# A change to a kernel

A Trainium2 kernel in raw Bass. Each change is traced through the code before it is run; then its result is given, and at the end why.

## The inputs

The reference program's inputs, by name, type and shape:

~~~text
x: float32 [16, 512, 128]
adj: int32 [16, 512, 512]
L0_gnn_weight: float32 [3, 128, 128]
L0_gnn_w_ih: float32 [384, 128]
L0_gnn_w_hh: float32 [384, 128]
L0_gnn_b_ih: float32 [384]
L0_gnn_b_hh: float32 [384]
L0_ffn_gamma: float32 [128]
L0_ffn_beta: float32 [128]
L0_ffn_Wr: float32 [128, 8]
L0_ffn_br: float32 [8]
L0_ffn_W1: float32 [8, 128, 256]
L0_ffn_b1: float32 [8, 256]
L0_ffn_W2: float32 [8, 256, 128]
L0_ffn_b2: float32 [8, 128]
L1_gnn_W: float32 [128, 128]
L1_gnn_a: float32 [256]
L1_ffn_W_fx: float32 [128, 512]
L1_ffn_b_fx: float32 [512]
L1_ffn_W_x: float32 [128, 512]
L1_ffn_b_x: float32 [512]
L1_ffn_W_slice: float32 [64, 64]
L1_ffn_b_slice: float32 [64]
L1_ffn_W_q: float32 [64, 64]
L1_ffn_W_k: float32 [64, 64]
L1_ffn_W_v: float32 [64, 64]
L1_ffn_W_out: float32 [512, 128]
L1_ffn_b_out: float32 [128]
L1_ffn_temperature: float32 [1, 8, 1, 1]
L2_gnn_W_msg: float32 [128, 128]
L2_gnn_W_upd: float32 [128, 128]
L2_gnn_bias: float32 [128]
L2_ffn_W_in: float32 [128, 644]
L2_ffn_conv_w: float32 [384, 4]
L2_ffn_conv_b: float32 [384]
L2_ffn_dt_bias: float32 [4]
L2_ffn_A_log: float32 [4]
L2_ffn_D: float32 [4]
L2_ffn_norm_w: float32 [256]
L2_ffn_W_out: float32 [256, 128]
L2_ffn_W_lin: float32 [128, 128]
L2_ffn_b_lin: float32 [128]
L3_gnn_Wq0: float32 [128, 128]
L3_gnn_bq0: float32 [128]
L3_gnn_Wk0: float32 [128, 128]
L3_gnn_bk0: float32 [128]
L3_gnn_Wv0: float32 [128, 128]
L3_gnn_bv0: float32 [128]
L3_gnn_Wq1: float32 [256, 128]
L3_gnn_bq1: float32 [128]
L3_gnn_Wk1: float32 [256, 128]
L3_gnn_bk1: float32 [128]
L3_gnn_Wv1: float32 [256, 128]
L3_gnn_bv1: float32 [128]
L3_gnn_Wout: float32 [384, 128]
L3_gnn_bout: float32 [128]
L3_ffn_attention_mask: float32 [8, 1, 1, 2048]
L3_ffn_wr: float32 [128, 1]
L3_ffn_br: float32 [1]
L3_ffn_w1: float32 [128, 512]
L3_ffn_b1: float32 [512]
L3_ffn_w2: float32 [512, 128]
L3_ffn_b2: float32 [128]
~~~

## The kernel

This version passes the check below. Parts that the changes do not touch are left out, as marked.

~~~python
from contextlib import ExitStack
import concourse.bass as bass
import numpy as np
from concourse import mybir
F32 = mybir.dt.float32
BF16 = mybir.dt.bfloat16
I32 = mybir.dt.int32
ALU = mybir.AluOpType
ACT = mybir.ActivationFunctionType
AX = mybir.AxisListType.X
P = 128
LANES = 2
D = 128
N = 512
T = N // P
EPS = 1e-5
GNN0_STEPS = 3
EXPERTS, EXPERT_H = 8, 256
# ... lines 19 to 22 left out
SH, SG, SD = 8, 64, 64
PAIRS = SH // 2
MH, MD, MS = 4, 64, 64
MI = MH * MD
TAPS = 4
AH, AD = 4, 32
FH = 512
KEPT = N // 2 - 1
BIG = 2.0 ** 60
SCRATCH = 9216
# ... lines 33 to 65 left out
class Steps:
    def __init__(self, eng, sem):
        self.eng, self.sem, self.n = eng, sem, 0
# ... lines 69 to 71 left out
    def wait(self):
        self.eng.wait_ge(self.sem, self.n)
def nth(k, b, steps=None, lag=0):
    if b == 0:
        return k + 1 + max(0, k - lag)
    return k + 1 + (k + 1 if lag == 0 else min(steps, k + lag + 1))
# ... lines 78 to 93 left out
def build(nc, x, adj, weights, raw, out):
# ... lines 95 to 103 left out
    with ctx:
        def sb(name, shape, dt=F32):
            return ctx.enter_context(nc.sbuf_tensor(name, shape, dt))
        def sem(name):
# ... lines 108 to 114 stand in the diff
        minus_half = sb("minus_half", [P, T])
        XIN = [sb(f"x_in{b}", [P, T, D]) for b in range(LANES)]
        XLN = [sb(f"x_in_ln{b}", [P, T, D]) for b in range(LANES)]
        X = [sb(f"x{b}", [P, T, D]) for b in range(LANES)]
        XN = [sb(f"xn{b}", [P, T, 132]) for b in range(LANES)]
        XT = [sb(f"xT{b}", [P, N]) for b in range(LANES)]
        ADJ = [sb(f"adj{b}", [P, T, N], I32) for b in range(LANES)]
        AF = [sb(f"adjf{b}", [P, T, N]) for b in range(LANES)]
        NM = [sb(f"nomask{b}", [P, T, N], BF16) for b in range(LANES)]
        stats = [sb(f"stats{b}", [P, T, 6]) for b in range(LANES)]
        mv = [sb(f"mv{b}", [P, T, 2]) for b in range(LANES)]
        ve = [sb(f"ve{b}", [P, T]) for b in range(LANES)]
        rstd = [sb(f"rstd{b}", [P, T]) for b in range(LANES)]
        SC = [sb(f"scratch{b}", [P, SCRATCH]) for b in range(LANES)]
        PS = [[ctx.enter_context(nc.psum_tensor(f"ps{b}_{i}", [P, 512], F32)) for i in range(4)] for b in range(LANES)]
        def W(name, rows=P):
            a, n = w_at[name]
            return weights_sb[0:rows, a:a + n]
        def R(name, rows=P):
            a, n = raw_at[name]
            return SC[0][0:rows, a:a + n]
        def M(name, rows=P):
            a, n = made_at[name]
            return made_sb[0:rows, a:a + n]
        def cut(b, at, n, rows=P):
            return SC[b][0:rows, at:at + n]
        def ps(b, i, n=512, rows=P, at=0):
            return PS[b][i][0:rows, at:at + n]
        def tile(t, n=P):
            return slice(t * n, (t + 1) * n)
# ... lines 145 to 148 left out
        ident = W("ident")
# ... lines 150 to 158 left out
        PAD = TAPS - 1
        CW = N + PAD + 1
# ... lines 161 to 168 stand in the diff
        mid_order = in_turn(MID_STEPS, MID_LAGS)
        loaded, first_loaded, first_x_loaded = sem("weights_loaded"), sem("first_loaded"), sem("first_x_loaded")
        prep_pe, prep_dve, prep_act = sem("prep_pe"), sem("prep_dve"), sem("prep_act")
        x_step, x_root = sem("first_x_step"), sem("first_x_root")
        with nc.Block() as block:
            @block.sync
            def _(sp):
                for b in lanes:
                    sp.dma_start(XIN[b][:, :, :], x_rows[b]).then_inc(first_x_loaded, 16)
                sp.dma_start(SC[0][:, 0:raw_cols], raw).then_inc(loaded, 16)
                sp.dma_start(weights_sb[:, :], weights).then_inc(loaded, 16)
                for b in lanes:
                    sp.dma_start(ADJ[b][:, :, :], adj_rows[b]).then_inc(first_loaded, 16)
                sp.wait_ge(first_loaded, 16 * LANES)
# ... lines 183 to 199 left out
            def _(v):
                v.memset(minus_half[:, :], -0.5)
                v.wait_ge(first_x_loaded, 16 * LANES)
# ... lines 203 to 207 left out
                for b in lanes:
# ... lines 209 to 212 left out
                for b in lanes:
                    last = v.tensor_scalar(ve[b][:, :], mv[b][:, :, 1], EPS, None, ALU.add)
                last.then_inc(x_step, 1)
                v.wait_ge(x_root, LANES)
                for b in lanes:
                    for t in range(T):
                        v.tensor_scalar(XLN[b][:, t, :], XIN[b][:, t, :], mv[b][:, t, 0:1], rstd[b][:, t:t + 1], ALU.subtract, ALU.mult)
# ... lines 220 to 226 stand in the diff
                v.reciprocal(M("f1_rtemp"), M("f1_rtemp")).then_inc(prep_dve, 1)
                for q in ("g3_wq0", "g3_wq1", "g3_bq0", "g3_bq1"):
                    v.tensor_scalar(M(q), R(q), AD ** -0.5, None, ALU.mult)
                v.wait_ge(prep_pe, 1)
                for k, bank in enumerate((ps(1, 2, 3 * D), ps(1, 3, 3 * D), ps(0, 0, 3 * D, P, D))):
                    v.tensor_copy(M("g0_wgi")[:, tile(k, 3 * D)], bank)
                v.tensor_copy(M("g1_wa1"), ps(0, 0, 1).to_broadcast([P, P]))
                v.tensor_copy(M("g1_wa2"), ps(0, 0, 1, P, 1).to_broadcast([P, P]))
                v.tensor_scalar(M("f1_wqk", SD), ps(0, 0, SD, SD, 64), SD ** -0.5, None, ALU.mult)
                for k in range(2):
                    v.tensor_scalar(M("f2_wol")[:, tile(k)], ps(0, 3, D, P, k * D), R("f2_normw")[:, k:k + 1], None, ALU.mult)
                    v.tensor_copy(M("f1_wvo", SD)[:, tile(k, 512)], ps(1, k, 512, SD))
                v.wait_ge(prep_dve, 2)
                rtemp = spread(M("f1_rtemp"), 2, [P, SH, SG])
                v.tensor_tensor(M("f1_ws").rearrange("p (h g) -> p h g", h=SH), ps(0, 1).rearrange("p (h g) -> p h g", h=SH),
                                rtemp, ALU.mult)
                bias = cut(1, 0, SH * SG)
# ... lines 244 to 251 left out
                for k in range(3):
                    v.tensor_copy(part_bf[:, :], bias).then_inc(prep_dve, 1)
# ... lines 254 to 256 left out
                    v.tensor_tensor(bias, bias, part_bf[:, :], ALU.subtract).then_inc(prep_dve, 1)
# ... lines 258 to 266 left out
            def _(act):
                act.wait_ge(loaded, 32)
                act.activation(M("f2_nega"), R("f2_alog"), ACT.Exp).then_inc(prep_act, 1)
        names = [
# ... lines 271 to 276 left out
            "wh_psum", "wh_ready", "f_ready", "z1_psum", "z1_ready", "u1_ready", "p1_ready", "p1T_psum", "p1T_ready",
# ... lines 278 to 280 left out
            "tv_psum", "tv_ready", "sc_psum", "sc_shifted", "sc_exp", "eT_psum", "eT_ready", "u_psum", "us_ready", "so_psum", "bout_added",
            "adjf_ready", "h2_psum", "h2_ready", "upd_psum", "msg_psum",
# ... lines 283 to 289 stand in the diff
        s = {name: sem(name) for name in names}
        first_sem, last_sem = s[names[0]].num, s[names[-1]].num
        assert last_sem - first_sem == len(names) - 1
        def weights_T(b, h):
# ... lines 294 to 301 stand in the diff
        rounds = graphs // LANES
        with nc.Fori(0, rounds) as i:
            after = (i + 1) % rounds
            with nc.Block() as block:
                @block.sync
                def _(sp):
                    for b in lanes:
                        sp.wait_ge(s[f"x_new{b}"], 1)
                        g = bass.ds(after * LANES + b, 1)
                        sp.dma_start(XIN[b][:, :, :], x_rows[g].rearrange("a p t d -> (a p) t d")).then_inc(s["next_x_loaded"], 16)
                    for b in lanes:
                        sp.wait_ge(s["adjf_ready"], b + 1)
                        g = bass.ds(after * LANES + b, 1)
                        sp.dma_start(ADJ[b][:, :, :], adj_rows[g].rearrange("a p t n -> (a p) t n")).then_inc(s["next_loaded"], 16)
                    for b in lanes:
                        c_rows = SC[b][MS:P, F2_XS + 2 * N:F2_XS + 3 * N]
                        sp.wait_ge(s["silu_ready"], 3 * b + 1)
                        sp.dma_start(cut(b, F2_CC, N, MS), c_rows).then_inc(s[f"cc_ready{b}"], 16)
                        sp.dma_start(SC[b][MS:P, F2_CC:F2_CC + N], c_rows).then_inc(s[f"cc_ready{b}"], 16)
# ... lines 321 to 324 left out
                    sp.wait_ge(s["stored"], 16 * LANES)
                    sp.wait_ge(s["next_loaded"], 16 * LANES)
                @block.tensor
                def _(pe):
                    def mm(o, lhsT, rhs, start=True, stop=True, **k):
                        return pe.matmul(o, lhsT, rhs, start=start, stop=stop, **k)
                    def to_columns(b, k):
                        if k != G0:
                            pe.wait_ge(s[f"xn_ready{b}"], k)
                        rows = XLN[b] if k == G0 else XN[b]
# ... lines 335 to 337 left out
                    def g0_messages(b, k):
                        h = XT[b]
                        if k == 0:
                            pe.wait_ge(s[f"xT_ready{b}"], G0 + 1)
                            rows = [XLN[b][:, t, :] for t in range(T)]
                        else:
                            pe.wait_ge(s["h_ready"], nth(k - 1, b))
                            rows = [cut(b, G0_M, N)[:, tile(t)] for t in range(T)]
# ... lines 346 to 352 left out
                        else:
                            pe.wait_ge(s["rows_ready"], nth(k - 1, b))
# ... lines 355 to 358 left out
                    def g0_gates(b, k):
                        pe.wait_ge(s["aggr_ready"], nth(k, b))
# ... lines 361 to 366 left out
                    def g0_back(b):
                        pe.wait_ge(s["h_ready"], nth(GNN0_STEPS - 1, b))
# ... lines 369 to 411 left out
                    def g1_project(b):
                        to_columns(b, G1)
                        pe.wait_ge(s[f"xT_ready{b}"], G1 + 1)
                        for t in range(T):
                            mm(ps(b, 1, D, P, t * D), XT[b][:, tile(t)], W("g1_w"))
                            last = mm(ps(b, 2, P, P, t * P), XT[b][:, tile(t)], M("g1_wa1"))
                        last.then_inc(s["wh_psum"], 1)
                    def g1_scores(b, t):
                        if t == 0:
                            pe.wait_ge(s["wh_ready"], b + 1)
                            pe.wait_ge(s["f_ready"], b + 1)
# ... lines 423 to 429 stand in the diff
                            pe.wait_ge(s["p1T_ready"], g1_tile(t - 2, b))
                        for j in range(T):
                            last = pe.transpose(ps(b, 2 + t % 2, P, P, j * P), cut(b, G1_P + t % 2 * N, N)[:, tile(j)], ident)
# ... lines 433 to 478 left out
                    def f1_attend(b):
                        pe.wait_ge(s["tk_ready"], b + 1)
                        tk = cut(b, F1_TK, N, SD)
                        mm(ps(b, 1, N, SD), M("f1_wqk", SD), tk).then_inc(s["qp_psum"], 1)
# ... lines 483 to 589 left out
                    def f2_out(b):
                        pe.wait_ge(s["yg_ready"], b + 1)
                        for t in range(T):
                            for k in range(2):
                                last = mm(ps(b, 0, D, P, t * D), cut(b, F2_YG + k * N, N)[:, tile(t)], M("f2_wol")[:, tile(k)],
# ... lines 595 to 600 left out
                    def g3_project(b, layer):
                        if layer == 0:
                            to_columns(b, G3)
                            pe.wait_ge(s[f"xT_ready{b}"], G3 + 1)
                            ins = [XT[b][:, :]]
# ... lines 606 to 611 stand in the diff
                            for n, a in enumerate(ins):
                                mm(ps(b, bank), w[:, tile(n)], a, start=n == 0, stop=n == layer)
                        for t in range(T):
# ... lines 615 to 640 stand in the diff
                                last = mm(PS[b][3][h * AD:(h + 1) * AD, tile(pair, 2 * P)], cut(b, G3_V + j * D, D)[:, tile(h, AD)],
                                          weights_T(b, h)[:, tile(j, 2 * P)], start=j == 0, stop=j == T - 1, tile_position=(0, h * AD))
                        last.then_inc(s["pv_psum"], 1)
                    def g3_out(b):
                        pe.wait_ge(s["h3_ready"], nth(1, b))
                        ins = [XT[b][:, :], cut(b, G3_H, N), cut(b, G3_H + N, N)]
# ... lines 647 to 656 left out
                    def f3_hidden(b, k):
                        if k >= 2:
                            pe.wait_ge(s["hid3_ready"], nth(k - 2, b))
# ... lines 660 to 665 left out
                    def f3_out(b):
                        pe.wait_ge(s["hid3_ready"], nth(3, b))
# ... lines 668 to 755 left out
                    for b, i in mid_order:
                        mid_step(b, i)
# ... lines 758 to 771 stand in the diff
                        turns(f3_hidden, k)
                        if k == 1:
# ... lines 774 to 776 left out
                def _(act):
                    def f(o, a, func, **k):
                        return act.activation(o, a, func, **k)
                    def columns_out(b, k):
                        act.wait_ge(s[f"xT_psum{b}"], k + 1)
                        if k == F0:
                            f(XT[b][:, :], ps(b, 0), ACT.Identity, scale=W("f0_gamma"), bias=W("f0_beta")).then_inc(s[f"xT_ready{b}"], 1)
                        else:
                            f(XT[b][:, :], ps(b, 0), ACT.Copy).then_inc(s[f"xT_ready{b}"], 1)
                    def g0_messages(b, k):
                        if k:
                            act.wait_ge(s["rows_psum"], nth(k - 1, b))
                            f(cut(b, G0_M, N), ps(b, 1), ACT.Copy).then_inc(s["rows_ready"], 1)
                    def g0_gates(b, k):
                        act.wait_ge(s["rz_psum"], nth(k, b))
                        f(cut(b, G0_R, N), ps(b, 2), ACT.Sigmoid, bias=M("g0_brz")[:, 0:1]).then_inc(s["r_ready"], 1)
                        f(cut(b, G0_Z, N), ps(b, 3), ACT.Sigmoid, bias=M("g0_brz")[:, 1:2])
                    def g0_candidate(b, k):
                        act.wait_ge(s["u_ready"], nth(k, b))
                        f(cut(b, G0_U, N), cut(b, G0_U, N), ACT.Tanh, bias=W("g0_bih")[:, 2:3]).then_inc(s["n_ready"], 1)
# ... lines 797 to 807 left out
                    def g1_project(b):
                        act.wait_ge(s["wh_psum"], b + 1)
                        f(cut(b, G1_WH, N), ps(b, 1), ACT.Copy).then_inc(s["wh_ready"], 1)
                    def g1_scores(b, t):
                        act.wait_ge(s["z1_psum"], g1_tile(t, b))
# ... lines 813 to 816 left out
                        f(cut(b, G1_Z + t % 2 * N, N), ps(b, t % 2), ACT.Identity, bias=cut(b, G1_F + t, 1)).then_inc(s["z1_ready"], 1)
                    def g1_exp(b, t):
# ... lines 819 to 821 left out
                        f(cut(b, G1_P + t % 2 * N, N), cut(b, G1_U + t % 2 * N, N), ACT.Exp, bias=cut(b, G1_MX + t, 1),
                          accum_out=cut(b, G1_SUM + t, 1)).then_inc(s["p1_ready"], 1)
                    def g1_turned(b, t):
                        act.wait_ge(s["p1T_psum"], g1_tile(t, b))
                        pt = cut(b, G1_PT, T * N).rearrange("p (j n) -> p j n", j=T)
                        f(pt[:, :, tile(t)], ps(b, 2 + t % 2).rearrange("p (j n) -> p j n", j=T), ACT.Copy).then_inc(s["p1T_ready"], 1)
                    def g1_elu(b):
                        act.wait_ge(s["o1_neg"], b + 1)
                        f(cut(b, G1_NEG, N), cut(b, G1_NEG, N), ACT.Exp).then_inc(s["elu_exp"], 1)
                    def f1_exp(b, t):
                        act.wait_ge(s["sl_shifted"], f1_tile(t, b))
                        sw = cut(b, F1_SW + t * N, N)
                        f(sw, sw, ACT.Exp).then_inc(s["sl_exp"], 1)
                    def f1_turned(b, t):
                        act.wait_ge(s["swT_psum"], f1_tile(t, b))
                        swt = cut(b, F1_SWT, T * N).rearrange("p (k n) -> p k n", k=PAIRS)
                        f(swt[:, :, tile(t)], ps(b, 2 + t % 2).rearrange("p (k n) -> p k n", k=PAIRS), ACT.Copy).then_inc(s["swT_ready"], 1)
                    def f1_project(b):
                        act.wait_ge(s["sT_psum"], b + 1)
                        f(cut(b, F1_ST, N), ps(b, 2), ACT.Copy).then_inc(s["sT_ready"], 1)
                    def f1_attend(b):
                        act.wait_ge(s["qp_psum"], b + 1)
                        f(cut(b, F1_QP, N, SD), ps(b, 1, N, SD), ACT.Copy).then_inc(s["qp_ready"], 1)
                        act.wait_ge(s["tv_psum"], b + 1)
                        f(cut(b, F1_TV, N, SG), ps(b, 2, N, SG), ACT.Copy)
                        f(cut(b, F1_TV + N, N, SG), ps(b, 3, N, SG), ACT.Copy).then_inc(s["tv_ready"], 1)
                        act.wait_ge(s["sc_shifted"], b + 1)
                        e = cut(b, F1_E, PAIRS * SG)
                        f(e, e, ACT.Exp).then_inc(s["sc_exp"], 1)
                    def g2_project(b):
                        act.wait_ge(s["h2_psum"], b + 1)
                        f(XN[b][:, :, 0:D], ps(b, 1).rearrange("p (t d) -> p t d", t=T), ACT.Copy).then_inc(s["h2_ready"], 1)
# ... lines 854 to 865 left out
                    def f2_silu(b):
                        for n, k in enumerate((2, 0, 1)):
                            act.wait_ge(s["conv_ready"], 3 * b + n + 1)
                            xs = cut(b, F2_XS + k * N, N)
                            f(xs, xs, ACT.Silu, bias=W("f2_convb")[:, k:k + 1]).then_inc(s["silu_ready"], 1)
                    def f2_softplus(b):
                        act.wait_ge(s["dt_v"], b + 1)
                        f(cut(b, F2_S + 16, 16), cut(b, F2_S + 16, 16), ACT.Exp).then_inc(s["dt_e"], 1)
# ... lines 874 to 876 left out
                    def f2_rows(b):
                        for n, c in enumerate((1, 2, 3, 0)):
                            act.wait_ge(s["row_psum"], T * b + n + 1)
                            f(AF[b][:, c, :], ps(b, c), ACT.Exp).then_inc(s["re_ready"], 1)
                    def f2_decays(b):
                        act.wait_ge(s["dd_ready"], T * b + T)
                        for q in range(2):
                            e = cut(b, F2_E + 2 * q * N, 2 * N)
                            f(e, e, ACT.Exp).then_inc(s["e_ready"], 1)
                    def f2_square(b):
                        act.wait_ge(s["yg_ready"], b + 1)
# ... lines 888 to 914 stand in the diff
                    def f3_hidden(b, k):
                        act.wait_ge(s["hid3_psum"], nth(k, b))
                        f(cut(b, F3_HID + k * N, N), ps(b, k % 2), ACT.Gelu_apprx_tanh, bias=W("f3_b1")[:, k:k + 1]).then_inc(s["hid3_ready"], 1)
                    def turns(g, *args):
                        for b in lanes:
                            g(b, *args)
                    turns(columns_out, G0)
                    for k in range(GNN0_STEPS):
                        for b in lanes:
# ... lines 924 to 926 left out
                            elif k:
# ... lines 928 to 959 left out
                    def mid_step(b, i):
# ... lines 961 to 990 left out
                        if i == T + 17:
                            columns_out(b, G3)
                            g3_project(b, 0)
                    for b, i in mid_order:
                        mid_step(b, i)
# ... lines 996 to 1007 stand in the diff
                        turns(f3_hidden, k)
                @block.vector
                def _(v):
# ... lines 1011 to 1013 left out
                    def ts(o, a, s1, op0, s2=None, op1=ALU.bypass, **k):
                        return v.tensor_scalar(o, a, s1, s2, op0, op1, **k)
# ... lines 1016 to 1019 left out
                    def layernorm(b, n, src, twice=False):
                        rows = XLN[b] if n == NEXT else XN[b]
# ... lines 1022 to 1029 left out
                        scale, shift = (1 + EPS, EPS * EPS) if twice else (1.0, EPS)
                        ts(ve[b][:, :], mv[b][:, :, 1], scale, ALU.mult, shift, ALU.add).then_inc(s[f"var_ready{b}"], 1)
                        v.wait_ge(s[f"rstd_ready{b}"], LN_COUNT[n])
                        for t in range(T):
                            last = ts(rows[:, t, 0:D], src[:, t, 0:D], mv[b][:, t, 0:1], ALU.subtract, rstd[b][:, t:t + 1], ALU.mult)
                        if n != NEXT:
                            last.then_inc(s[f"xn_ready{b}"], 1)
                    def new_x(b, k, ins):
                        ins.then_inc(s[f"x_new{b}"], 1)
                        v.wait_ge(s[f"x_new{b}"], k + 1)
# ... lines 1040 to 1046 stand in the diff
                    def g0_gates(b, k):
                        h, r, z, u = XT[b][:, :], cut(b, G0_R, N), cut(b, G0_Z, N), cut(b, G0_U, N)
                        v.wait_ge(s["r_ready"], nth(k, b))
                        v.wait_ge(s["n_psum"], nth(k, b))
# ... lines 1051 to 1053 left out
                        v.wait_ge(s["n_ready"], nth(k, b))
                        own(tt(r, h, u, ALU.subtract))
# ... lines 1056 to 1064 left out
                    def f0_gate(b):
# ... lines 1066 to 1077 left out
                        before = spread(W("before"), 1, [P, T, EXPERTS * EXPERTS])
# ... lines 1079 to 1123 left out
                    def g1_scores(b, t):
# ... lines 1125 to 1130 left out
                        v.tensor_reduce(cut(b, G1_MX + t, 1), u, AX, ALU.max, negate=True).then_inc(s["u1_ready"], 1)
# ... lines 1132 to 1149 left out
                    def f1_logits(b, t):
# ... lines 1151 to 1154 left out
                        tt(heads(sw), heads(ps(b, t % 2)), spread(mx, 2, [P, SH, SG]), ALU.subtract).then_inc(s["sl_shifted"], 1)
                    def f1_sums(b, t):
# ... lines 1157 to 1160 left out
                        v.reciprocal(ri, sm).then_inc(s["sl_rsum"], 1)
# ... lines 1162 to 1183 left out
                    def f1_attend(b):
# ... lines 1185 to 1188 left out
                        tt(heads(e), heads(ps(b, 0, PAIRS * SG)), spread(mx, 2, [P, PAIRS, SG]), ALU.subtract).then_inc(s["sc_shifted"], 1)
# ... lines 1190 to 1244 left out
                    def f2_softplus(b):
                        v.wait_ge(s["dt_e"], b + 1)
                        ts(small(b, 2), small(b, 1), 1.0, ALU.add).then_inc(s["dt_u"], 1)
                    def f2_decay(b):
# ... lines 1249 to 1263 left out
                        tt(tiles(da), tiles(dt), spread(M("f2_nega"), 1, [P, T, MH]), ALU.mult).then_inc(s["da_ready"], 1)
# ... lines 1265 to 1299 left out
                    def f2_state(b):
                        v.wait_ge(s["pv_zero"], b + 1)
                        for c in range(T - 1):
# ... lines 1303 to 1305 left out
                            for half in range(2):
                                rows = slice(half * MS, (half + 1) * MS)
# ... lines 1308 to 1325 left out
                    def f2_end(b):
                        v.wait_ge(s["ym_psum"], b + 1)
                        ts(small(b, 10)[:, 0:T], first_column(ps(b, 1)), 1.0 / MI, ALU.mult, EPS, ALU.add).then_inc(s["ms_ready"], 1)
# ... lines 1329 to 1333 left out
                        new_x(b, 5, last)
                    def g3_project(b, layer):
# ... lines 1336 to 1356 stand in the diff
                        own(tt(tiles(o), tiles(ps(b, 0)), spread(W("g3_bout"), 1, [P, T, D]), ALU.add))
                        own.wait()
                        new_x(b, 6, stt(X[b][:, :, :], tiles(o), 0.0, X[b][:, :, :], ALU.max, ALU.add))
                    def f3_router(b):
                        v.wait_ge(s["w3_psum"], b + 1)
                        ts(cut(b, F3_W, T), first_column(ps(b, 3)), W("f3_br"), ALU.add).then_inc(s["w3_ready"], 1)
                    def f3_rank(b):
# ... lines 1364 to 1368 left out
                        for t in range(T):
                            cmp = cut(b, F3_CMP + t * (N + P), N + P)
                            if t:
                                ts(cmp[:, 0:t * P], ps(b, 2, t * P), w[:, t:t + 1], ALU.is_ge, None, ALU.add, accum_out=cnt[:, 3 * t:3 * t + 1])
                            ts(cmp[:, t * P:N], ps(b, 2, N - t * P, P, t * P), w[:, t:t + 1], ALU.is_gt, None, ALU.add,
                               accum_out=cnt[:, 3 * t + 1:3 * t + 2])
                            last = stt(cmp[:, N:N + P], ps(b, 2, P, P, t * P), w[:, t:t + 1], W("lower"), ALU.is_equal, ALU.mult,
                                       accum_out=cnt[:, 3 * t + 2:3 * t + 3])
# ... lines 1377 to 1417 left out
                    for e in range(EXPERTS + F0_LAG):
# ... lines 1419 to 1423 left out
                        if e == F0_LAG + 1:
                            v.wait_ge(s["next_x_loaded"], 16 * LANES)
# ... lines 1426 to 1439 left out
                    def mid_step(b, i):
# ... lines 1441 to 1475 left out
                        if i == T + 16:
                            f2_end(b)
                            layernorm(b, G3, X[b])
                        if i == T + 17:
                            g3_project(b, 0)
                    for b, i in mid_order:
                        mid_step(b, i)
# ... lines 1483 to 1496 stand in the diff
                    turns(f3_router)
                    turns(f3_rank)
                    turns(f3_end)
                @block.gpsimd
                def _(g):
# ... lines 1502 to 1510 left out
                    def g2_adjacency(b):
                        g.wait_ge(s["aggr_psum"], nth(GNN0_STEPS - 1, b))
                        g.tensor_copy(AF[b][:, :, :], ADJ[b][:, :, :]).then_inc(s["adjf_ready"], 1)
                    def f2_reading(b):
# ... lines 1515 to 1518 left out
                        for half in range(2):
                            rows = slice(half * MS, (half + 1) * MS)
                            cc = SC[b][rows, F2_CC + P:F2_CC + T * P].rearrange("p (c n) -> p c n", c=T - 1)
                            ce = SC[b][rows, F2_CE:F2_CE + (T - 1) * MI].rearrange("p (c k n) -> p c k n", c=T - 1, k=2)
                            g.tensor_tensor(ce, re[rows, 1:T, half::2, :], spread(cc, 2, [MS, T - 1, 2, P]), ALU.mult).then_inc(s["ce_ready"], 1)
# ... lines 1524 to 1531 stand in the diff
                    for b in lanes:
                        root(b, NEXT)
                    for b in lanes:
                        g2_adjacency(b)
                    for b in lanes:
                        root(b, G1)
                    def mid_step(b, i):
                        if i == 0:
                            root(b, F1)
                            g.wait_ge(s[f"xn_ready{b}"], F1)
# ... lines 1542 to 1548 left out
                        if i == T + 10:
                            g.wait_ge(s[f"xn_ready{b}"], F2)
# ... lines 1551 to 1553 left out
                            g.memset(cut(b, F2_PV, (T - 1) * MI), 0.0).then_inc(s["pv_zero"], 1)
                            f2_reading(b)
                        if i == T + 16:
# ... lines 1557 to 1570 stand in the diff
                        g.wait_ge(s[f"xn_ready{b}"], F3)
                        g.tensor_tensor(X[b][:, :, :], X[b][:, :, :], XN[b][:, :, 0:D], ALU.add).then_inc(s["xn_added"], 1)
            nc.gpsimd.sem_clear(range(first_sem, last_sem + 1))
            nc.all_engine_barrier()
def lay_out(inputs):
    def rows(a, n=P):
# ... lines 1577 to 1584 left out
    parts = {
        "ident": np.eye(P), "tri": index[:, None] <= index[None, :], "lower": index[:, None] > index[None, :],
# ... lines 1587 to 1642 left out
~~~

## The check

Each version is built for the chip and then run in the instruction-level simulator with its race detector on. The run must end, and the outputs must be finite and agree with the reference within bounds. A version can fail by a data race, a semaphore race, a deadlock, NaN or inf, wrong values, a read of memory that it has not written, or a refusal by the build. The simulator fills memory that was never written with NaN and refuses most reads of bytes that still belong to an earlier tile.

## Change 1, to the kernel above

~~~diff
--- before.py
+++ after.py
@@ -108,7 +108,7 @@
             return ctx.enter_context(nc.semaphore(name))
         weights_sb = sb("weights_sb", [P, w_cols])
         made_sb = sb("made_sb", [P, made_cols])
-        ident_big = sb("ident_big", [P, P], BF16)
+        ident_bf = sb("ident_bf", [P, P], BF16)
         ones_bf = sb("ones_bf", [P, P], BF16)
         bias_parts = sb("bias_parts", [P, SH * SG], BF16)
         part_bf = sb("part_bf", [P, SH * SG], BF16)
@@ -161,8 +161,9 @@
         F2_CIN, F2_XS, F2_CC, F2_Z, F2_XD, F2_BB, F2_GM, F2_CE, F2_XDD, F2_S = (
             0, 2048, 3840, 4352, 5376, 6400, 6912, 7424, 8192, 8960)
         F2_E, F2_PV, F2_YG, F2_SQ = 0, 3072, 0, 5376
-        G3_QZ, G3_K, G3_V, G3_P, G3_PT, G3_H, G3_MX, G3_SUM, G3_RI = 0, 2048, 2560, 3072, 5120, 7168, 8192, 8224, 8256
-        G3_RING = 4
+        G3_Q, G3_K, G3_V, G3_P, G3_PT, G3_H, G3_MX, G3_SUM, G3_RI = 0, 512, 1024, 1536, 5120, 7168, 8192, 8224, 8256
+        G3_RING = 6
+        G3_HEADS = ((0, 1, 2, 3), (2, 3, 0, 1))
         G3_O = 3072
         F3_HID, F3_W, F3_CMP, F3_CNT, F3_SC, F3_Y = 0, 2048, 2056, 4616, 4640, 4650
         lanes = range(LANES)
@@ -220,7 +221,7 @@
                 for b in lanes:
                     v.memset(XN[b][:, :, D:132], 1.0)
                 v.wait_ge(loaded, 32)
-                v.tensor_scalar(ident_big[:, :], ident, BIG, None, ALU.mult)
+                v.tensor_copy(ident_bf[:, :], ident)
                 v.tensor_tensor(M("g0_brz"), W("g0_bih")[:, 0:2], W("g0_bhh")[:, 0:2], ALU.add)
                 v.tensor_scalar(M("f1_rtemp"), R("f1_temp"), 0.1, 5.0, ALU.max, ALU.min).then_inc(prep_dve, 1)
                 v.wait_ge(prep_dve, 1)
@@ -283,7 +284,7 @@
             "xbc_psum", "dt_psum", "dt_v", "dt_e", "dt_u", "dt_ln", "xbc_ready", "zg_psum", "zg_ready", "conv_ready", "silu_ready", "cc_ready0", "cc_ready1",
             "da_ready", "ac_psum", "ac_ready", "xs_T", "xd_ready", "gt_psum", "gm_ready", "row_psum", "dd_ready", "re_ready", "e_ready",
             "ce_ready", "xdd_ready", "mt_ready", "st_psum", "pv_zero", "pv_ready", "yt_psum", "yg_ready", "sq_ready", "ym_psum", "ms_ready", "rs_ready", "blin_added",
-            "qkv_psum", "q_ready", "kv_ready", "qz_zero", "att_psum", "att_max", "att_exp", "att_rsum", "att_p", "pT_psum", "pT_even", "pT_odd",
+            "qkv_psum", "q_ready", "kv_ready", "att_psum", "att_max", "att_exp", "att_rsum", "att_p", "pT_psum", "pT_dve", "pT_act",
             "pv_psum", "h3_ready", "g3_psum",
             "w3_psum", "w3_ready", "row3_psum", "scale3_ready", "hid3_psum", "hid3_ready", "y3_psum", "xn_added",
         ]
@@ -294,8 +295,20 @@
             if h % 2:
                 return AF[b][:, :, :].rearrange("p t n -> p (t n)")[:, h // 2 * T * 2 * P:(h // 2 + 1) * T * 2 * P]
             return cut(b, G3_PT + h // 2 * T * 2 * P, T * 2 * P)
+        def turned_by_vector(layer, n, b):
+            return nth(layer * T + n // AH, b)
+        def turned_by_scalar(layer, n, b):
+            before = (layer * T + n // AH) * (AH - 1) * LANES
+            return before + (b + 1 if n % AH == 1 else LANES + 2 * b + n % AH - 1)
+        def in_pairs(k, b):
+            return k // 2 * 2 * LANES + 2 * b + k % 2 + 1
         def turned(eng, b, layer, n):
-            eng.wait_ge(s["pT_odd" if n % 2 else "pT_even"], nth((layer * T * AH + n) // 2, b))
+            if n % AH == 0:
+                eng.wait_ge(s["pT_dve"], turned_by_vector(layer, n, b))
+            else:
+                eng.wait_ge(s["pT_act"], turned_by_scalar(layer, n, b))
+        def probabilities(b, layer, n):
+            return cut(b, G3_P + (layer * T * AH + n) % G3_RING * N, N)
         G0, F0, G1, F1, G2, F2, G3, F3 = range(8)
         NEXT = "next"
         LN_COUNT = {F0: 1, NEXT: 2, G1: 3, F1: 4, G2: 5, F2: 6, G3: 7, F3: 8}
@@ -423,7 +436,7 @@
                         if t >= 2:
                             pe.wait_ge(s["z1_ready"], g1_tile(t - 2, b))
                         mm(ps(b, t % 2), M("g1_wa2"), XT[b][:, :], stop=False)
-                        mm(ps(b, t % 2), ident_big[:, :], NM[b][:, t, :], start=False).then_inc(s["z1_psum"], 1)
+                        mm(ps(b, t % 2), ident_bf[:, :], NM[b][:, t, :], start=False).then_inc(s["z1_psum"], 1)
                     def g1_turn(b, t):
                         pe.wait_ge(s["p1_ready"], g1_tile(t, b))
                         if t >= 2:
@@ -606,6 +619,7 @@
                         else:
                             pe.wait_ge(s["h3_ready"], nth(0, b))
                             turned(pe, b, 0, T * AH - 1)
+                            pe.wait_ge(s["att_max"], nth(T * AH // 2 - 1, b))
                             ins = [XT[b][:, :], cut(b, G3_H, N)]
                         wq, wk, wv = M(f"g3_wq{layer}"), W(f"g3_wk{layer}"), W(f"g3_wv{layer}")
                         for bank, w in ((1, wq), (2, wk)):
@@ -615,26 +629,29 @@
                             for n, a in enumerate(ins):
                                 last = mm(ps(b, 3, D, P, t * D), a[:, tile(t)], wv[:, tile(n)], start=n == 0, stop=n == layer)
                         last.then_inc(s["qkv_psum"], 1)
-                    def g3_scores(b, layer, n):
-                        q, h = divmod(n, AH)
-                        k = layer * T * AH + n
-                        if n == 0:
+                    def g3_scores(b, layer, p):
+                        k = layer * T * AH // 2 + p
+                        if p == 0:
                             pe.wait_ge(s["q_ready"], nth(layer, b))
                             pe.wait_ge(s["kv_ready"], nth(layer, b))
-                        if n >= 2:
-                            pe.wait_ge(s["att_exp"], nth(k - 2, b))
-                        mm(ps(b, n % 2), cut(b, G3_QZ + h * N, N)[:, tile(q)], cut(b, G3_K, N), stop=False)
-                        mm(ps(b, n % 2), ident_big[:, :], NM[b][:, q, :], start=False).then_inc(s["att_psum"], 1)
+                        else:
+                            pe.wait_ge(s["att_max"], nth(k - 1, b))
+                        for j in range(2):
+                            q, h = divmod(2 * p + j, AH)
+                            rows = slice(G3_HEADS[b][h] * AD, (G3_HEADS[b][h] + 1) * AD)
+                            last = mm(ps(b, j), SC[b][rows, G3_Q + q * P:G3_Q + (q + 1) * P], SC[b][rows, G3_K:G3_K + N],
+                                      tile_position=(G3_HEADS[b][h] * AD, 0))
+                        last.then_inc(s["att_psum"], 1)
                     def g3_turn(b, layer, n):
                         k = layer * T * AH + n
-                        pe.wait_ge(s["att_p"], nth(k, b))
+                        pe.wait_ge(s["att_p"], in_pairs(k, b))
                         if n >= 1:
                             turned(pe, b, layer, n - 1)
                         for j in range(T):
-                            last = pe.transpose(ps(b, 2, P, P, j * P), cut(b, G3_P + n % G3_RING * N, N)[:, tile(j)], ident)
+                            last = pe.transpose(ps(b, 2, P, P, j * P), probabilities(b, layer, n)[:, tile(j)], ident)
                         last.then_inc(s["pT_psum"], 1)
                     def g3_values(b, layer, pair):
-                        turned(pe, b, layer, AH * (2 * pair + 2) - 2)
+                        turned(pe, b, layer, AH * (2 * pair + 1))
                         turned(pe, b, layer, AH * (2 * pair + 2) - 1)
                         for j in range(T):
                             for h in range(AH):
@@ -758,14 +775,17 @@
                     for layer in range(2):
                         if layer:
                             turns(g3_project, layer)
-                        for n in range(T * AH + 3):
+                        for p in range(T * AH // 2 + 2):
                             for b in lanes:
-                                if n < T * AH:
-                                    g3_scores(b, layer, n)
-                                if n >= 3 and (n - 3) % (2 * AH) == 2 * AH - 1:
-                                    g3_values(b, layer, (n - 3) // (2 * AH))
-                                if 2 <= n < T * AH + 2:
-                                    g3_turn(b, layer, n - 2)
+                                if p < T * AH // 2:
+                                    g3_scores(b, layer, p)
+                            for b in lanes:
+                                if 1 <= p <= T * AH // 2:
+                                    g3_turn(b, layer, 2 * p - 2)
+                                if p >= 2 and (p - 2) % AH == AH - 1:
+                                    g3_values(b, layer, (p - 2) // AH)
+                                if 1 <= p <= T * AH // 2:
+                                    g3_turn(b, layer, 2 * p - 1)
                     turns(g3_out)
                     turns(f3_router)
                     for k in range(FH // P):
@@ -888,27 +908,21 @@
                         f(cut(b, F2_SQ, 2 * N), cut(b, F2_YG, 2 * N), ACT.Square).then_inc(s["sq_ready"], 1)
                     def g3_project(b, layer):
                         act.wait_ge(s["qkv_psum"], nth(layer, b))
-                        if layer == 0:
-                            act.wait_ge(s["qz_zero"], b + 1)
-                        for h in range(AH):
-                            rows = slice(h * AD, (h + 1) * AD)
-                            a = G3_QZ + h * N
-                            last = f(SC[b][rows, a:a + N], PS[b][1][rows, :], ACT.Identity, bias=M(f"g3_bq{layer}")[rows, :])
-                        last.then_inc(s["q_ready"], 1)
-                    def g3_exp(b, layer, n):
-                        k = layer * T * AH + n
+                        f(cut(b, G3_Q, N), ps(b, 1), ACT.Identity, bias=M(f"g3_bq{layer}")).then_inc(s["q_ready"], 1)
+                    def g3_exp(b, layer, p):
+                        k = layer * T * AH // 2 + p
                         act.wait_ge(s["att_max"], nth(k, b))
-                        if k >= G3_RING:
-                            act.wait_ge(s["pT_psum"], nth(k - G3_RING, b))
-                        f(cut(b, G3_P + n % G3_RING * N, N), ps(b, n % 2), ACT.Exp, bias=cut(b, G3_MX + n, 1),
-                          accum_out=cut(b, G3_SUM + n, 1)).then_inc(s["att_exp"], 1)
+                        for n in (2 * p, 2 * p + 1):
+                            w = probabilities(b, layer, n)
+                            last = f(w, w, ACT.Exp, scale=-1.0, bias=cut(b, G3_MX + n, 1), accum_out=cut(b, G3_SUM + n, 1))
+                        last.then_inc(s["att_exp"], 1)
                     def g3_turned(b, layer, n):
                         k = layer * T * AH + n
-                        act.wait_ge(s["pT_psum"], nth(k, b))
+                        act.wait_ge(s["pT_psum"], in_pairs(k, b))
                         if n == 2 * AH + 1:
                             act.wait_ge(s["pv_psum"], nth(2 * layer, b))
-                        pt = weights_T(b, n % AH).rearrange("p (j n) -> p j n", j=T)
-                        f(pt[:, :, tile(n // AH % 2)], ps(b, 2).rearrange("p (j n) -> p j n", j=T), ACT.Copy).then_inc(s["pT_odd"], 1)
+                        pt = weights_T(b, G3_HEADS[b][n % AH]).rearrange("p (j n) -> p j n", j=T)
+                        f(pt[:, :, tile(n // AH % 2)], ps(b, 2).rearrange("p (j n) -> p j n", j=T), ACT.Copy).then_inc(s["pT_act"], 1)
                     def g3_gather(b, layer):
                         act.wait_ge(s["pv_psum"], nth(2 * layer + 1, b))
                         f(cut(b, G3_H + layer * N, N), ps(b, 3), ACT.Copy).then_inc(s["h3_ready"], 1)
@@ -996,12 +1010,13 @@
                     for layer in range(2):
                         if layer:
                             turns(g3_project, layer)
-                        for n in range(T * AH + 2):
+                        for p in range(T * AH // 2 + 1):
                             for b in lanes:
-                                if n < T * AH:
-                                    g3_exp(b, layer, n)
-                                if n >= 2 and n % 2:
-                                    g3_turned(b, layer, n - 2)
+                                if p < T * AH // 2:
+                                    g3_exp(b, layer, p)
+                                for n in (2 * p - 2, 2 * p - 1):
+                                    if n > 0 and n % AH:
+                                        g3_turned(b, layer, n)
                         turns(g3_gather, layer)
                     turns(columns_out, F3)
                     for k in range(FH // P):
@@ -1040,7 +1055,7 @@
                     def g0_masks(b):
                         ts(AF[b][:, :, :], ADJ[b][:, :, :], 0, ALU.not_equal).then_inc(s["masks_ready"], 1)
                     def g1_masks(b):
-                        ts(NM[b][:, :, :], ADJ[b][:, :, :], 0, ALU.is_gt, 1.0, ALU.subtract)
+                        ts(NM[b][:, :, :], ADJ[b][:, :, :], 0, ALU.is_le, -BIG, ALU.mult)
                     def g0_messages(b, k):
                         v.wait_ge(s["aggr_psum"], nth(k, b))
                         v.tensor_copy(cut(b, G0_AG, N), ps(b, 1)).then_inc(s["aggr_ready"], 1)
@@ -1336,21 +1351,28 @@
                         v.wait_ge(s["qkv_psum"], nth(layer, b))
                         ts(cut(b, G3_K, N), ps(b, 2), W(f"g3_bk{layer}"), ALU.add)
                         tt(tiles(cut(b, G3_V, N)), tiles(ps(b, 3)), spread(W(f"g3_bv{layer}"), 1, [P, T, D]), ALU.add).then_inc(s["kv_ready"], 1)
-                    def g3_max(b, layer, n):
-                        k = layer * T * AH + n
+                    def g3_mask(b, layer, p):
+                        k = layer * T * AH // 2 + p
                         v.wait_ge(s["att_psum"], nth(k, b))
-                        v.tensor_reduce(cut(b, G3_MX + n, 1), ps(b, n % 2), AX, ALU.max, negate=True).then_inc(s["att_max"], 1)
-                    def g3_sum(b, layer, n):
-                        k = layer * T * AH + n
+                        for j in range(2):
+                            n = 2 * p + j
+                            old = layer * T * AH + n - G3_RING
+                            if old >= 0:
+                                v.wait_ge(s["pT_psum"], in_pairs(old, b))
+                            last = v.tensor_tensor_reduce(probabilities(b, layer, n), ps(b, j), NM[b][:, n // AH, :], -1.0, 4 * BIG,
+                                                          ALU.add, ALU.min, cut(b, G3_MX + n, 1))
+                        last.then_inc(s["att_max"], 1)
+                    def g3_sum(b, layer, p):
+                        k = layer * T * AH // 2 + p
                         v.wait_ge(s["att_exp"], nth(k, b))
-                        v.reciprocal(cut(b, G3_RI + n, 1), cut(b, G3_SUM + n, 1)).then_inc(s["att_rsum"], 1)
+                        v.reciprocal(cut(b, G3_RI + 2 * p, 2), cut(b, G3_SUM + 2 * p, 2)).then_inc(s["att_rsum"], 1)
                     def g3_turned(b, layer, n):
                         k = layer * T * AH + n
-                        v.wait_ge(s["pT_psum"], nth(k, b))
+                        v.wait_ge(s["pT_psum"], in_pairs(k, b))
                         if n == 2 * AH:
                             v.wait_ge(s["pv_psum"], nth(2 * layer, b))
-                        pt = weights_T(b, n % AH).rearrange("p (j n) -> p j n", j=T)
-                        v.tensor_copy(pt[:, :, tile(n // AH % 2)], ps(b, 2).rearrange("p (j n) -> p j n", j=T)).then_inc(s["pT_even"], 1)
+                        pt = weights_T(b, G3_HEADS[b][n % AH]).rearrange("p (j n) -> p j n", j=T)
+                        v.tensor_copy(pt[:, :, tile(n // AH % 2)], ps(b, 2).rearrange("p (j n) -> p j n", j=T)).then_inc(s["pT_dve"], 1)
                     def g3_end(b):
                         o = cut(b, G3_O, N)
                         v.wait_ge(s["g3_psum"], b + 1)
@@ -1483,14 +1505,17 @@
                     for layer in range(2):
                         if layer:
                             turns(g3_project, layer)
-                        for n in range(T * AH + 2):
+                        for p in range(T * AH // 2 + 1):
                             for b in lanes:
-                                if n < T * AH:
-                                    g3_max(b, layer, n)
-                                if 1 <= n <= T * AH:
-                                    g3_sum(b, layer, n - 1)
-                                if n >= 2 and n % 2 == 0:
-                                    g3_turned(b, layer, n - 2)
+                                if p < T * AH // 2:
+                                    g3_mask(b, layer, p)
+                                if b:
+                                    if p < T * AH // 2:
+                                        g3_sum(0, layer, p)
+                                elif p:
+                                    g3_sum(1, layer, p - 1)
+                                if p and (2 * p - 2) % AH == 0:
+                                    g3_turned(b, layer, 2 * p - 2)
                     for b in lanes:
                         g3_end(b)
                         layernorm(b, F3, X[b])
@@ -1524,8 +1549,8 @@
                             g.wait_ge(s["ce_ready"], 2 * b + half + 1)
                     def g3_normalise(b, layer, n):
                         k = layer * T * AH + n
-                        p = cut(b, G3_P + n % G3_RING * N, N)
-                        g.wait_ge(s["att_rsum"], nth(k, b))
+                        p = probabilities(b, layer, n)
+                        g.wait_ge(s["att_rsum"], nth(k // 2, b))
                         g.tensor_scalar(p, p, cut(b, G3_RI + n, 1), 1.0, ALU.mult, ALU.mult).then_inc(s["att_p"], 1)
                     for b in lanes:
                         root(b, F0)
@@ -1557,14 +1582,13 @@
                             g.wait_ge(s["ms_ready"], b + 1)
                             g.tensor_tensor(cut(b, F2_S + 11 * 16, T), cut(b, F2_S + 10 * 16, T), minus_half[:, :], ALU.pow).then_inc(s["rs_ready"], 1)
                             root(b, G3)
-                            g.wait_ge(s[f"xn_ready{b}"], G3)
-                            g.memset(cut(b, G3_QZ, AH * N), 0.0).then_inc(s["qz_zero"], 1)
                     for b, i in mid_order:
                         mid_step(b, i)
                     for layer in range(2):
-                        for n in range(T * AH):
+                        for p in range(T * AH // 2):
                             for b in lanes:
-                                g3_normalise(b, layer, n)
+                                for n in (2 * p, 2 * p + 1):
+                                    g3_normalise(b, layer, n)
                     for b in lanes:
                         root(b, F3)
                     for b in lanes:
~~~

### Trace

1. The hunks, in order.
- `ident_big` becomes `ident_bf`, same shape and dtype.
- G3 offsets: Q 0, K 512, V 1024, P 1536. `G3_RING` goes from 4 to 6, and `G3_HEADS` is new.
- Prep copies `ident` instead of scaling it by `BIG`.
- Semaphores: `qz_zero` goes; `pT_even`/`pT_odd` become `pT_dve`/`pT_act`.
- New helpers: `turned_by_vector`, `turned_by_scalar`, `in_pairs`, `probabilities`.
- PE: the g1 mask matmul uses `ident_bf`; `g3_project` gains an `att_max` wait; `g3_scores` does pairs with row tiles into banks 0 and 1; turn and values waits and the loop change.
- ScalarE: one Q write, in-place `Exp` per pair, and turns for `n % AH != 0`.
- VectorE: mask values, `g3_mask`, paired `g3_sum`, turns for `n % AH == 0`.
- GpSimd: the QZ memset and its `xn_ready` wait go; normalise runs in pairs.

2. Mask arithmetic. NM was 0 or -1 and multiplied `BIG` in the identity; now `ALU.is_le, -BIG, ALU.mult` gives 0 or -2^60, exact in BF16, times an identity of ones. The g1 sum is unchanged. `ident_bf` is written under its new name behind `v.wait_ge(loaded, 32)`, where the old name was.

3. Softmax signs. `g3_mask` has scale -1.0, `ALU.add`, `ALU.min` and start 4·BIG: it stores -(score + mask) and puts the minimum, which is -max, in MX. `Exp` with `scale=-1.0, bias=MX` gives exp(score + mask - max). A masked entry stores about +2^60, exponentiates to 0, and lies below 4·BIG. A fully masked row gives exp(0), which is finite. Operands: one PSUM input (F32) and one SBUF input (BF16), within the Trainium skill's limit of one PSUM tensor for VectorE (PSUM page). The signature of `tensor_tensor_reduce` is not printed; its arguments are consistent with this reading.

4. Layout. P takes 1536 + 6·512 = 4608, below PT at 5120. PT ends at 7168, H at 8192; MX, SUM and RI hold 16 columns each in slots of 32. `G3_O` = 3072 is now ring slot 3, but `g3_end` writes it after `g3_psum`, after every transpose. F3_HID 0..2048 covers Q, K, V and slot 0, all read before `h3_ready`, which `g3_out` waits for.

5. Does removing the memset expose old F2 bytes at 0..1536? YG is at 0..1024 and is read by PE `f2_out` and ScalarE `f2_square`. Q is written after `qkv_psum`, which follows `to_columns(b, G3)`, behind `layernorm(b, G3)`, behind `f2_end` with its `new_x(b, 5, last)`. PE issued its `f2_out` earlier, and matmuls complete in program order. Zeros are no longer needed because each matmul contracts only the 32 rows of its head. Nothing reads an unwritten Q: the `Identity` activation writes all 128 partitions, 512 columns.

6. Row tiles. Lane 0, p = 0: heads 0 and 1, rows 0..31 into bank 0 and 32..63 into bank 1; lane 1 has rows 64..95 and 96..127 in its own banks. `tile_position=(G3_HEADS[b][h] * AD, 0)` matches the operand start partition, which the TensorE page of the Trainium skill allows at 0/32/64/96. Could two row tiles meet in one bank? At p = 1 lane 0 sends rows 64..95 to bank 0, but `pe.wait_ge(s["att_max"], nth(k - 1, b))` first waits for VectorE to have read both banks, after p = 0's matmuls completed. `att_psum` sits on the second matmul; the same page says matmuls complete in program order across tiles, so it covers the first.

7. Counts, with `nth` at lag 0 giving 2k + b + 1. `att_psum`, `att_max`, `att_exp`: order p then lane, so p = 3 lane 1 is the 8th, and nth(3, 1) = 8. `att_rsum`: VectorE does sum(0,0) at p = 0, sum(1,0) then sum(0,1) at p = 1, and sum(1,7) at p = 8; the alternation holds, and normalise waits on nth(k//2, b). `att_p` and `pT_psum`: per p, lane 0 twice then lane 1 twice; in_pairs(5, 1) = 8 + 2 + 1 + 1 = 12, the last of the third group of four.
`pT_dve`: n = 0, 4, 8, 12 at p = 1, 3, 5, 7; layer 1 n = 4 lane 0 waits nth(5, 0) = 11, which is 8 + 2 + 1. `pT_act`: lane 0 n1, lane 1 n1, then lane 0 n2, n3, lane 1 n2, n3 are 1..6; the helper gives 1, 2, 3, 4, 5, 6. Each is raised by one engine only.

8. Ring. Layer 0, n = 6 rewrites slot 0 after `pT_psum` for old = 0. Layer 1, n = 0 is index 16, slot 4, old = 10, also slot 4. ScalarE and GpSimd touch the slot only later, through `att_max`, `att_exp` and `att_rsum`. The wait removed from `g3_exp` lives on in `g3_mask`.

9. Turned weights. n = 8 on VectorE and n = 9 on ScalarE overwrite what pair 0 reads; both wait `pv_psum`. n = 10, 11 follow on ScalarE, n = 12 on VectorE. Values for pair 0 wait for n = 4 on VectorE and n = 7 on ScalarE, which covers 0..7. Heads: both writers use `G3_HEADS[b][n % AH]`, while values reads by physical `h`; all four heads are filled for each q. Layer 1's n = 0 comes after `h3_ready`, hence after the second `pv_psum`.

10. Banks between layers. Project layer 1 overwrites bank 1 (last VectorE read: pair 7, closed by the new `att_max` nth(7, b)), bank 2 (closed by turned 15) and bank 3 (closed by `h3_ready`). Scores then wait `q_ready` and `kv_ready`, which release banks 1 and 2 for scores and transposes. Bank 0 at layer 0 was read by `columns_out`, covered by `xT_ready`.

11. Could the new order deadlock? At step p PE issues both scores first, needing masks p-1. Turn(2p-2) of lane 0 needs sum(0,p-1), done in VectorE step p-1. Turn of lane 1 needs sum(1,p-1), which follows mask(0,p), whose score is already issued. mask(p) needs transposes of pair p-3, from PE step p-2. Turn n for odd n waits for n-1: n = 2 is turned by ScalarE after exp(0,p), which needs only mask(0,p). At p = 5 turn 8 precedes values 0, VectorE's turn 8 waits for that `pv_psum`, and turn 9 follows: no cycle. At p = 8 n = 14, 15 are turned, and PE's p = 9 issues values for pair 1.

12. Statistics. RI and SUM columns are rewritten in layer 1, after `qkv_psum`, itself after every `att_p` of layer 0. MX is rewritten after VectorE has waited on `att_exp`.

13. Forecast: the riskiest new access is the pair of row-tiled score matmuls reusing banks 0 and 1 with a different row tile each step; the `att_max` wait closes it. No fault appears in the counts, ring or order. The remaining doubt is the exact form of `tensor_tensor_reduce` and of the row tile in the builder. The change is expected to pass.

Verdict before the run: it passes the check (chance of passing: 82 in 100).

### Result

The version passed the check. It also gave the right result on a Trainium2 chip.

## Why change 1 passed

A near version failed with a data race:

~~~text
PsumBankConflict: PSUM bank conflict (core 0): DVE READ(ps1_2) and the earlier PE WRITE(ps1_2) both use PSUM bank 6, partitions 0-31, and nothing orders them: the earlier instruction is PE instruction #907 and engine DVE is only synchronized with PE instructions through #903.
Prior Instruction I-1360 :  PE Matmult out=[dt.float32@ps1_2_set+384:[[512, 128], [1, 128]]] in=[dt.float32@weights_sb_set:[[10208, 128], [1, 128]], dt.float32@scratch1_set+1920:[[9216, 128], [1, 128]]] start_tensor_calc=True stop_tensor_calc=True is_transpose=True tile_size=(128, 128) tile_position=(0, 0)  update:S[pT_psum]++1
[cut]
~~~

From that version to this one:

~~~diff
--- before.py
+++ after.py
@@ -299,5 +299,8 @@
             return nth(layer * T + n // AH, b)
         def turned_by_scalar(layer, n, b):
-            return nth((layer * T + n // AH) * (AH - 1) + n % AH - 1, b)
+            before = (layer * T + n // AH) * (AH - 1) * LANES
+            return before + (b + 1 if n % AH == 1 else LANES + 2 * b + n % AH - 1)
+        def in_pairs(k, b):
+            return k // 2 * 2 * LANES + 2 * b + k % 2 + 1
         def turned(eng, b, layer, n):
             if n % AH == 0:
@@ -642,5 +645,5 @@
                     def g3_turn(b, layer, n):
                         k = layer * T * AH + n
-                        pe.wait_ge(s["att_p"], nth(k, b))
+                        pe.wait_ge(s["att_p"], in_pairs(k, b))
                         if n >= 1:
                             turned(pe, b, layer, n - 1)
@@ -916,5 +919,5 @@
                     def g3_turned(b, layer, n):
                         k = layer * T * AH + n
-                        act.wait_ge(s["pT_psum"], nth(k, b))
+                        act.wait_ge(s["pT_psum"], in_pairs(k, b))
                         if n == 2 * AH + 1:
                             act.wait_ge(s["pv_psum"], nth(2 * layer, b))
@@ -1356,5 +1359,5 @@
                             old = layer * T * AH + n - G3_RING
                             if old >= 0:
-                                v.wait_ge(s["pT_psum"], nth(old, b))
+                                v.wait_ge(s["pT_psum"], in_pairs(old, b))
                             last = v.tensor_tensor_reduce(probabilities(b, layer, n), ps(b, j), NM[b][:, n // AH, :], -1.0, 4 * BIG,
                                                           ALU.add, ALU.min, cut(b, G3_MX + n, 1))
@@ -1366,5 +1369,5 @@
                     def g3_turned(b, layer, n):
                         k = layer * T * AH + n
-                        v.wait_ge(s["pT_psum"], nth(k, b))
+                        v.wait_ge(s["pT_psum"], in_pairs(k, b))
                         if n == 2 * AH:
                             v.wait_ge(s["pv_psum"], nth(2 * layer, b))
~~~

It could most easily have broken on the count for `pT_psum`. At each `p` the tensor engine runs `g3_turn(b, layer, 2 * p - 2)` and `g3_turn(b, layer, 2 * p - 1)` for lane 0, then both for lane 1. The increments therefore come as lane 0 n 0, lane 0 n 1, lane 1 n 0, lane 1 n 1. `in_pairs(0, 1)` is 3, which matches lane 1's first transpose.

The near version had `v.wait_ge(s["pT_psum"], nth(k, b))`, and `nth(0, 1)` is 2: lane 0's second turn meets it. VectorE then copied `ps1_2` while lane 1's transposes could still be writing it. The message fits: the unordered write is transpose column 384 of `ps1_2`, the fourth of its group, and it carries the `pT_psum` increment. DVE is ordered only through #903, four before #907, likely lane 0's last transpose of n 1. The source offset 1920 is ring slot 0 plus 384, likely n 0.

In the kernel before the change, turns alternated lanes one at a time, so `nth` was the true count there. The rule that two engines need ordering on one PSUM bank and quadrant comes from the message and the Trainium skill's PSUM page. The semaphore order comes from the code.

The trace in hindsight. The forecast was right. Step 7 decided it: it recounted the pair order and `in_pairs(5, 1)` = 8 + 2 + 1 + 1 = 12, the increment of lane 1's second turn at `p` = 3.

Step 5's claim that `f2_out` was issued earlier rests on left-out lines of `mid_step`, and step 3 inferred the argument order of `tensor_tensor_reduce`. The result settles the two doubts of step 13: the builder accepts `tensor_tensor_reduce` and the row tiles as written, and the outputs agree with the reference. The row-tiled scores that step 13 named as riskiest were not what failed in the near version. The pair counts were.

To carry over. When a loop changes from one item per lane to two items per lane in turn, recount each wait on a shared semaphore from the new issue order, starting with the second lane's first item.
